# Spacing out the indirect scatter and gather DMAs on the GpSimd queue with a small dummy instruction, plus its buffer and semaphore

A Trainium2 kernel in raw Bass, reviewed for correctness before it was run.

## The reference

~~~python
import numpy as np
import jax
import jax.numpy as jnp
def _softmax(x, axis=-1):
    return jax.nn.softmax(x, axis=axis)
def _gelu(x):
    return jax.nn.gelu(x, approximate=True)
def _silu(x):
    return jax.nn.silu(x)
def _sigmoid(x):
    return jax.nn.sigmoid(x)
def _layernorm(x, axis=-1, eps=1e-05):
    m = jnp.mean(x, axis=axis, keepdims=True)
    v = jnp.var(x, axis=axis, keepdims=True)
    return (x - m) / jnp.sqrt(v + eps)
def _scatter_add(tgt, idx, src, axis=0):
    return tgt.at[idx].add(src)
def _segment_sum(src, seg, n):
    return jax.ops.segment_sum(src, seg, n)
kernel_name = 'mk_vit_tower_d1_tok_img256_r4_34f72c'
def setup_inputs(seed: int=0):
    np.random.seed(seed)
    _w = jnp.asarray
    def _rec_inputs():
        import jax
        import jax.numpy as jnp
        _rk = jax.random.key(seed)
        x = -0.000392918 + 0.999932 * jax.random.normal(jax.random.fold_in(_rk, 1), (16, 1, 128, 512), jnp.float32)
        return x
    x = _rec_inputs()
    def _L0_tok_setup():
        import jax, jax.numpy as jnp
        import numpy as np
        PATCH = 8
        EMBED = 64
        N_MELS = 128
        N_FRAMES = 512
        BATCH = 64
        NUM_PATCHES = N_MELS // PATCH * (N_FRAMES // PATCH)
        key = jax.random.key(seed)
        k1, k2, k3, k4 = jax.random.split(key, 4)
        x = jax.random.normal(k1, (BATCH, 1, N_MELS, N_FRAMES), dtype=jnp.float32)
        W = jax.random.normal(k2, (EMBED, PATCH * PATCH), dtype=jnp.float32) * (1.0 / np.sqrt(PATCH * PATCH))
        b = jax.random.normal(k3, (EMBED,), dtype=jnp.float32) * 0.01
        pos_embed = jax.random.normal(k4, (1, NUM_PATCHES, EMBED), dtype=jnp.float32) * 0.02
        return {'x': x, 'W': W, 'b': b, 'pos_embed': pos_embed}
    _L0_tok_all = _L0_tok_setup()
    _L0_tok_in = {k: v for k, v in _L0_tok_all.items() if k in ('W', 'b', 'pos_embed')}
    del _L0_tok_all
    def _L0_attn_setup():
        import jax, jax.numpy as jnp
        import numpy as np
        IN_C = 64
        KEY_C = 64
        VAL_C = 64
        HEADS = 8
        key = jax.random.key(seed)
        ks = jax.random.split(key, 9)
        s = 0.02
        return {'x': jax.random.normal(ks[0], (4, 2048, IN_C), dtype=jnp.float32), 'Wk': jax.random.normal(ks[1], (KEY_C, IN_C), dtype=jnp.float32) * s, 'bk': jax.random.normal(ks[2], (KEY_C,), dtype=jnp.float32) * s, 'Wq': jax.random.normal(ks[3], (KEY_C, IN_C), dtype=jnp.float32) * s, 'bq': jax.random.normal(ks[4], (KEY_C,), dtype=jnp.float32) * s, 'Wv': jax.random.normal(ks[5], (VAL_C, IN_C), dtype=jnp.float32) * s, 'bv': jax.random.normal(ks[6], (VAL_C,), dtype=jnp.float32) * s, 'Wr': jax.random.normal(ks[7], (IN_C, VAL_C), dtype=jnp.float32) * s, 'br': jax.random.normal(ks[8], (IN_C,), dtype=jnp.float32) * s}
    _L0_attn_all = _L0_attn_setup()
    _L0_attn_in = {k: v for k, v in _L0_attn_all.items() if k in ('Wk', 'bk', 'Wq', 'bq', 'Wv', 'bv', 'Wr', 'br')}
    del _L0_attn_all
    def _L0_ffn_setup():
        import jax, jax.numpy as jnp
        import numpy as np
        D_MODEL = 64
        N_EXPERTS = 16
        HIDDEN = 128
        SCALE = 0.02
        key = jax.random.key(seed)
        ks = jax.random.split(key, 5)
        x = jax.random.normal(ks[0], (4, 2048, D_MODEL), dtype=jnp.float32)
        gate_w = jax.random.normal(ks[1], (D_MODEL, N_EXPERTS), dtype=jnp.float32) * SCALE
        gate_b = jnp.zeros((N_EXPERTS,), dtype=jnp.float32)
        w1 = jax.random.normal(ks[2], (N_EXPERTS, D_MODEL, HIDDEN), dtype=jnp.float32) * SCALE
        w2 = jax.random.normal(ks[3], (N_EXPERTS, D_MODEL, HIDDEN), dtype=jnp.float32) * SCALE
        w3 = jax.random.normal(ks[4], (N_EXPERTS, HIDDEN, D_MODEL), dtype=jnp.float32) * SCALE
        return {'x': x, 'gate_w': gate_w, 'gate_b': gate_b, 'w1': w1, 'w2': w2, 'w3': w3}
    _L0_ffn_all = _L0_ffn_setup()
    _L0_ffn_in = {k: v for k, v in _L0_ffn_all.items() if k in ('gate_w', 'gate_b', 'w1', 'w2', 'w3')}
    del _L0_ffn_all
    return {'x': x, 'L0_tok_W': _L0_tok_in['W'], 'L0_tok_b': _L0_tok_in['b'], 'L0_tok_pos_embed': _L0_tok_in['pos_embed'], 'L0_attn_Wk': _L0_attn_in['Wk'], 'L0_attn_bk': _L0_attn_in['bk'], 'L0_attn_Wq': _L0_attn_in['Wq'], 'L0_attn_bq': _L0_attn_in['bq'], 'L0_attn_Wv': _L0_attn_in['Wv'], 'L0_attn_bv': _L0_attn_in['bv'], 'L0_attn_Wr': _L0_attn_in['Wr'], 'L0_attn_br': _L0_attn_in['br'], 'L0_ffn_gate_w': _L0_ffn_in['gate_w'], 'L0_ffn_gate_b': _L0_ffn_in['gate_b'], 'L0_ffn_w1': _L0_ffn_in['w1'], 'L0_ffn_w2': _L0_ffn_in['w2'], 'L0_ffn_w3': _L0_ffn_in['w3']}
def reference(x, L0_tok_W, L0_tok_b, L0_tok_pos_embed, L0_attn_Wk, L0_attn_bk, L0_attn_Wq, L0_attn_bq, L0_attn_Wv, L0_attn_bv, L0_attn_Wr, L0_attn_br, L0_ffn_gate_w, L0_ffn_gate_b, L0_ffn_w1, L0_ffn_w2, L0_ffn_w3):
    import jax
    import jax.numpy as jnp
    def _L0_tok_ref(x, W, b, pos_embed):
        import jax, jax.numpy as jnp
        import numpy as np
        PATCH = 8
        EMBED = 64
        N_MELS = 128
        N_FRAMES = 512
        BATCH = 64
        NUM_PATCHES = N_MELS // PATCH * (N_FRAMES // PATCH)
        B = x.shape[0]
        mp, fp = (N_MELS // PATCH, N_FRAMES // PATCH)
        xs = x[:, 0]
        patches = xs.reshape(B, mp, PATCH, fp, PATCH).transpose(0, 1, 3, 2, 4).reshape(B, mp * fp, PATCH * PATCH)
        emb = jnp.einsum('bnk,ek->bne', patches, W) + b
        return emb + pos_embed
    def _L0_attn_ref(x, Wk, bk, Wq, bq, Wv, bv, Wr, br):
        import jax, jax.numpy as jnp
        import numpy as np
        IN_C = 64
        KEY_C = 64
        VAL_C = 64
        HEADS = 8
        n, N, c = x.shape
        xi = x.reshape(n, c, N)
        K = jnp.einsum('oc,ncs->nos', Wk, xi) + bk[None, :, None]
        Q = jnp.einsum('oc,ncs->nos', Wq, xi) + bq[None, :, None]
        V = jnp.einsum('oc,ncs->nos', Wv, xi) + bv[None, :, None]
        dk = KEY_C // HEADS
        dv = VAL_C // HEADS
        Kh = K.reshape(n, HEADS, dk, N)
        Qh = Q.reshape(n, HEADS, dk, N)
        Vh = V.reshape(n, HEADS, dv, N)
        Kh = jax.nn.softmax(Kh, axis=3)
        Qh = jax.nn.softmax(Qh, axis=2)
        ctx = jnp.einsum('nhks,nhvs->nhkv', Kh, Vh)
        att = jnp.einsum('nhkv,nhks->nhvs', ctx, Qh)
        agg = att.reshape(n, VAL_C, N)
        rep = jnp.einsum('ov,nvs->nos', Wr, agg) + br[None, :, None]
        out = rep + xi
        return jnp.transpose(out, (0, 2, 1))
    def _L0_ffn_ref(x, gate_w, gate_b, w1, w2, w3):
        import jax, jax.numpy as jnp
        import numpy as np
        D_MODEL = 64
        N_EXPERTS = 16
        HIDDEN = 128
        SCALE = 0.02
        n_experts = w1.shape[0]
        logits = jnp.einsum('bsd,de->bse', x, gate_w) + gate_b
        probs = jax.nn.softmax(logits, axis=-1)
        top_probs, top_idx = jax.lax.top_k(probs, 2)
        top_probs = top_probs / jnp.sum(top_probs, axis=-1, keepdims=True)
        dispatch = jnp.sum(jax.nn.one_hot(top_idx, n_experts, dtype=x.dtype) * top_probs[..., None], axis=-2)
        h1 = jnp.einsum('bsd,edh->bseh', x, w1)
        h2 = jnp.einsum('bsd,edh->bseh', x, w2)
        hidden = jax.nn.silu(h1) * h2
        expert_out = jnp.einsum('bseh,eho->bseo', hidden, w3)
        return jnp.einsum('bseo,bse->bso', expert_out, dispatch)
    h = _L0_tok_ref(x, L0_tok_W, L0_tok_b, L0_tok_pos_embed)
    h = h + _L0_attn_ref(_layernorm(h, axis=-1), L0_attn_Wk, L0_attn_bk, L0_attn_Wq, L0_attn_bq, L0_attn_Wv, L0_attn_bv, L0_attn_Wr, L0_attn_br)
    h = h + _L0_ffn_ref(_layernorm(h, axis=-1), L0_ffn_gate_w, L0_ffn_gate_b, L0_ffn_w1, L0_ffn_w2, L0_ffn_w3)
    return h
_drawn_inputs = setup_inputs
def setup_inputs(seed=0):
    import zlib
    import numpy as np
    out = dict(_drawn_inputs(seed))
    spreads = {'L0_ffn_gate_b': (0.0, 0.8)}
    factors = {'L0_tok_b': 6.007,
     'L0_tok_pos_embed': 2.849,
     'L0_attn_Wk': 8.0,
     'L0_attn_bk': 8.0,
     'L0_attn_Wq': 8.0,
     'L0_attn_bq': 8.0,
     'L0_attn_Wv': 8.0,
     'L0_attn_bv': 8.0,
     'L0_attn_Wr': 8.0,
     'L0_attn_br': 4.265,
     'L0_ffn_gate_w': 8.0,
     'L0_ffn_w1': 8.0,
     'L0_ffn_w2': 8.0,
     'L0_ffn_w3': 8.0}
    for name, (base, spread) in spreads.items():
        noise = np.random.default_rng([zlib.crc32(name.encode()), seed]).standard_normal(out[name].shape)
        drawn = base * np.exp(spread * noise) if base else spread * noise
        out[name] = jnp.asarray(drawn.astype(out[name].dtype))
    for name, factor in factors.items():
        out[name] = (out[name] * factor).astype(out[name].dtype)
    return out
~~~

## The kernel before

This version passed the check below.

Parts that the change does not touch are left out, as marked.

~~~python
from contextlib import ExitStack
import concourse.bass as bass
from concourse import mybir
F32 = mybir.dt.float32
F32R = mybir.dt.float32r
BF16 = mybir.dt.bfloat16
U32 = mybir.dt.uint32
ACT = mybir.ActivationFunctionType
ALU = mybir.AluOpType
AX_X = mybir.AxisListType.X
P = 128
IMAGES, MELS, FRAMES = 16, 128, 512
PATCH = 8
E = 64
TOKENS = (MELS // PATCH) * (FRAMES // PATCH)
HEAD = 8
HEADS2 = P // HEAD
EXPERTS, HIDDEN = 16, 128
EPS = 1e-5
PAIRS = IMAGES // 2
BLOCKS = TOKENS // P
COLS = 2 * BLOCKS
GROUP = 4
GROUPS = 12
TILES = GROUP * GROUPS
assert TILES * P >= 2 * 2 * TOKENS + (EXPERTS - 1) * (P - 1)
SLOTS = TILES * P
MIXW = E + 1
ATT = ((0, 3), (3, 6), (6, 8))
BIG = 3.0e38
ROOT = E ** -0.5
ROUNDS = 3
MAGIC = float(2 ** 23)
STEPS = 12
EMBED = (0, 1)
NORM1, MEAN = 2, 3
KEYS, KTURN, QUERIES, VALUES = 4, 5, 6, 7
CONTEXT, QTURN, ATTEND, NORM2 = 8, 9, 10, 11
LOGITS, RANK, BASE, OWNER = 12, 13, 14, 15
LAST_STEP = 15
LAG, SCATTER = 23, 15
def gather_from(m):
    return (45, 39, 38)[max(0, m - (PAIRS - 3))]
def sum_steps(m):
    return gather_from(m) + 4, gather_from(m) + 7
SPAN = STEPS * (PAIRS - 1) + sum_steps(PAIRS - 1)[1] + 1
GROUPS_ALL = GROUPS * PAIRS
def vit_kernel(nc, x, tok_w, tok_b, pos, wk, bk, wq, bq, wv, bv, wr, br, gate_w, gate_b, w1, w2, w3, out):
    xi_dram = nc.dram_tensor("xi_scratch", (2, 2, TOKENS, E), F32, kind="Internal").ap()
    rows_dram = [nc.dram_tensor(f"rows_scratch{n}", (SLOTS, 2 * E), F32, kind="Internal").ap() for n in range(3)]
    y_dram = [nc.dram_tensor(f"y_scratch{n}", (SLOTS, E), F32, kind="Internal").ap() for n in range(3)]
    with ExitStack() as ctx:
        def sb(name, shape, dt=F32):
            return ctx.enter_context(nc.sbuf_tensor(name, shape, dt))
        def bank(name, width=512):
            return ctx.enter_context(nc.psum_tensor(name, [P, width], F32))
        def sem(name):
            return ctx.enter_context(nc.semaphore(name))
        ident = sb("ident", [P, P])
        ones = sb("ones", [P, P])
        ones_r = sb("ones_r", [P, P], F32R)
        ones_b = sb("ones_b", [P, P], BF16)
        before_f = sb("before_f", [P, P])
        before_b = sb("before_b", [P, P], BF16)
        head_mask = sb("head_mask", [P, P])
        image_mask = sb("image_mask", [P, 2])
        block_mask = sb("block_mask", [P, BLOCKS])
        rev_id = sb("rev_id", [P, EXPERTS])
        tile_id = sb("tile_id", [EXPERTS, TILES])
        upto = sb("upto", [EXPERTS, EXPERTS])
        earlier = sb("earlier", [EXPERTS, COLS, EXPERTS])
        tok_in = sb("tok_in", [E, E])
        tok_mean = sb("tok_mean", [P, PATCH])
        w_patch = sb("w_patch", [P, PATCH, BLOCKS, E])
        w_mean = sb("w_mean", [P, PATCH, BLOCKS, 2])
        pos_in = sb("pos_in", [P, BLOCKS, E])
        emb_bias = sb("emb_bias", [P, E])
        pos_mean = sb("pos_mean", [P, BLOCKS])
        proj_k = sb("proj_k", [P, P])
        proj_qv = sb("proj_qv", [P, 2, P])
        wr_cols = sb("wr_cols", [P, 2, MIXW])
        wr_mean = sb("wr_mean", [P, 1])
        turn_cols = sb("turn_cols", [P, 2, MIXW])
        br_in = sb("br_in", [P, E])
        br_mean = sb("br_mean", [P, 1])
        br_cols = sb("br_cols", [P, 2, MIXW])
        k_bias = sb("k_bias", [P, 1])
        qv_bias = sb("qv_bias", [P, 2, 2, P], F32R)
        gate_in = sb("gate_in", [P, EXPERTS])
        gate_cols = sb("gate_cols", [P, 2, EXPERTS])
        gate_bias = sb("gate_bias", [P, EXPERTS])
        w_hi = sb("w_hi", [P, EXPERTS, 2, HIDDEN], F32R)
        w_lo = sb("w_lo", [P, EXPERTS, 2, HIDDEN], F32R)
        w3_sb = sb("w3_sb", [P, EXPERTS, E])
        x_in = sb("x_in", [P, 2, FRAMES])
        x_cols = sb("x_cols", [P, PATCH, P])
        squares = sb("squares", [P, 2 * BLOCKS * E])
        mean_emb = sb("mean_emb", [P, 2, BLOCKS])
        ssq1 = sb("ssq1", [P, 2, BLOCKS])
        rough = [sb(f"rough{n}", [P, COLS]) for n in range(2)]
        halved = [sb(f"halved{n}", [P, COLS]) for n in range(2)]
        squared = [sb(f"squared{n}", [P, COLS]) for n in range(2)]
        rstd1 = sb("rstd1", [P, 2, BLOCKS])
        xi = sb("xi", [P, 2, BLOCKS, E])
        base = sb("base", [P, BLOCKS, 2, E])
        hx = sb("hx", [P, TOKENS])
        kmax = sb("kmax", [P, 1])
        kmax_b = sb("kmax_b", [P, 1])
        kshift = sb("kshift", [P, 1])
        kexp = sb("kexp", [P, TOKENS])
        ksum = sb("ksum", [P, 1])
        kinv = sb("kinv", [P, 1])
        kT = sb("kT", [P, BLOCKS, P])
        vals = sb("vals", [P, BLOCKS, P])
        qmax = sb("qmax", [P, BLOCKS, HEADS2])
        qs = sb("qs", [P, BLOCKS, P])
        qsum = sb("qsum", [P, BLOCKS * HEADS2])
        qinv = sb("qinv", [P, BLOCKS * HEADS2])
        ctxT = sb("ctxT", [P, P])
        mix = sb("mix", [P, 2 * MIXW])
        qsT = kexp
        RING = 4
        tok_spread = kT[0:E, :, :]
        tok_w_all = vals[:, 0:4, :].rearrange("p t (a e) -> p (t a) e", e=E)
        proj_in = vals[0:E, 4:8, :].rearrange("p t (d e) -> p t d e", e=E)
        qv_bias_in = qs[0:1, 0:4, :].rearrange("p (j n) c -> p j n c", n=2)
        qv_hi = qs[0:1, 4:8, :].rearrange("p (j n) c -> p j n c", n=2).bitcast(F32R)
        h2 = [sb(f"h2_{n}", [P, BLOCKS, 2, E]) for n in range(RING)]
        mean_all = [sb(f"mean_all{n}", [P, BLOCKS, 2]) for n in range(RING)]
        ssq2 = sb("ssq2", [P, COLS])
        rstd2 = sb("rstd2", [P, COLS])
        z = sb("z", [P, BLOCKS, 2, E])
        z_parts = [sb(f"z_parts{n}", [P, BLOCKS, 2, 2, E], F32R) for n in range(2)]
        zT = squares
        logits = sb("logits", [P, COLS, EXPERTS])
        top = [sb(f"top{n}", [P, COLS]) for n in range(2)]
        at_top = sb("at_top", [P, COLS, EXPERTS])
        first = sb("first", [P, COLS])
        hot = [sb(f"hot{n}", [P, COLS, EXPERTS]) for n in range(2)]
        others = sb("others", [P, COLS, EXPERTS])
        hot_b = sb("hot_b", [P, COLS, EXPERTS], BF16)
        hot_sum = sb("hot_sum", [P, EXPERTS])
        margin = sb("margin", [P, COLS])
        odds = sb("odds", [P, COLS])
        odds_sum = sb("odds_sum", [P, COLS])
        gate = [[sb(f"gate{n}_{r}", [P, COLS]) for r in range(2)] for n in range(RING)]
        filled = sb("filled", [EXPERTS, 1])
        rounded = sb("rounded", [EXPERTS, 1])
        tiles = sb("tiles", [EXPERTS, 1])
        tiles_all = sb("tiles_all", [EXPERTS, P])
        ends = sb("ends", [EXPERTS, 1])
        past = sb("past", [EXPERTS, TILES])
        owner = [sb(f"owner{n}", [1, TILES], U32) for n in range(3)]
        placed = [sb(f"placed{r}", [P, COLS, EXPERTS]) for r in range(2)]
        place_f = sb("place_f", [P, 2, COLS])
        place = [sb(f"place{n}", [P, 2, COLS], U32) for n in range(RING)]
        rows = [sb(f"rows{n}", [P, GROUP, 2, E]) for n in range(3)]
        rowsT = [sb(f"rowsT{n}", [P, GROUP * P], F32R) for n in range(2)]
        tanh = sb("tanh", [P, GROUP, HIDDEN])
        twice = sb("twice", [P, GROUP, HIDDEN])
        hid = [sb(f"hid{n}", [P, GROUP, HIDDEN]) for n in range(2)]
        hidT = [sb(f"hidT{n}", [P, GROUP * P]) for n in range(2)]
        y = [sb(f"y{n}", [P, GROUP, E]) for n in range(2)]
        sums = sb("sums", [P, 4, TOKENS])
        w12_in = sums[:, :, :].rearrange("p a (e n h) -> p (a e) n h", n=2, h=HIDDEN)
        y_of = [sums[:, r, :].rearrange("p (t b e) -> p t b e", b=2, e=E) for r in range(2)]
        part = sums[:, 2, :].rearrange("p (t b e) -> p t b e", b=2, e=E)
        result = sums[:, 3, :].rearrange("p (t b e) -> p t b e", b=2, e=E)
        zeros = tanh
        turn_ps = bank("turn_ps")
        h_ps = bank("h_ps", 1024)
        hidT_ps = bank("hidT_ps")
        y_ps = bank("y_ps")
        wide_ps = bank("wide_ps", 1024)
        side_ps = bank("side_ps")
        names = """const_ready tok_in_done tok_spread_done tok_turned tok_centered w_patch_done pos_loaded pos_done
            small_in proj_turned weights_done experts_in experts_hi experts_ready rows_cleared rows_zeroed
            x_turned emb_ps_ready mean_ps_ready mean_emb_ready squared1 ssq1_ready root1_step rstd1_ready
            xi_ready base_ready xi_stored hx_in k_ps_ready kmax_ready kmax_b_ready kshift_ready k_exp
            kT_ps_ready kT_ready qv_ps_ready qmax_ready q_shifted v_ready q_exp qsum_ready qinv_ready
            q_ready ctx_ps_ready ctx_ready mix_ps_ready kinv_ready mix_scaled qT_ps_ready qsT_ready
            att_ps_ready h2_ready mean_ready squared2 ssq2_ready root2_step rstd2_ready z_ready z_hi_ready z_split
            zT_ps_ready zT_ready logits_ps_ready logits_ready picked hot_ready hot_sum_ready margin_ready odds_ready
            odds_sum_ready gate_ready gates_ready rank_ps_ready tiles_ready tiles_spread base_ps_ready ends_ready
            past_ready owner_ps_ready owner_ready ranked place_summed place_ready
            rowsT_ps_ready rowsT_ready h_done tanh_done twice_done hid_done hidT_ps_ready hidT_ready y_done y_ready
            part_ready gated_ready result_ready result_out""".split()
        S = {n: sem(n) for n in names}
        x_loaded = sem("x_loaded")
        scattered = [sem(f"scattered{n}") for n in range(3)]
        rows_in = [sem(f"rows_in{n}") for n in range(3)]
        y_stored = [sem(f"y_stored{n}") for n in range(2)]
        gathered = [sem(f"gathered{n}") for n in range(2)]
        block = ctx.enter_context(nc.Block())
        CONSTS = 15
        WEIGHTS = 7 + 6 + 2 + 2 + 10 + 2 + 1 + 2 + 3
        SMALL_DMAS = 8 + 2 + 1 + 8 + 2 + 1
        def steps_at(s):
            for m in range(PAIRS):
                k = s - STEPS * m
                if 0 <= k <= LAST_STEP:
                    yield m, k
        def sums_at(s):
            for m in range(PAIRS):
                for h in range(2):
                    if s == STEPS * m + sum_steps(m)[h]:
                        yield m, h
        def wait(eng, name, count):
            if count > 0:
                eng.wait_ge(S[name], count)
        def wait_on(eng, signal, count):
            if count > 0:
                eng.wait_ge(signal, count)
        def part_of(n):
            t0, t1 = ATT[n]
            src = (wide_ps[:, 0:512], wide_ps[:, 512:1024], side_ps[:, :])[n]
            return slice(t0, t1), src[:, 0:(t1 - t0) * 2 * MIXW].rearrange("p (t b e) -> p t b e", b=2, e=MIXW)
        @block.sync
        def _(sp):
            def small(dst, src, signal="small_in"):
                sp.dma_start(dst, src).then_inc(S[signal], 16)
            def load_x(m):
                wait(sp, "x_turned", m)
                for b in range(2):
                    for par in range(2):
                        src = x[2 * m + b, 0].rearrange("(t i2) f -> t i2 f", i2=2 * PATCH)[:, par * PATCH:(par + 1) * PATCH, :]
                        sp.dma_start(x_in[b * E:(b + 1) * E, par, :], src).then_inc(x_loaded, 16)
            def move_xi(m):
                wait(sp, "att_ps_ready", 3 * m)
                for b in range(2):
                    wait(sp, "xi_ready", 2 * m + b + 1)
                    sp.dma_start(xi_dram[m % 2, b].rearrange("(t s) e -> s t e", s=P), xi[:, b, :, :]).then_inc(S["xi_stored"], 16)
                wait(sp, "xi_stored", 32 * (m + 1))
                for b in range(2):
                    sp.dma_start(hx[b * E:(b + 1) * E, :],
                                 xi_dram[m % 2, b].rearrange("(c r) e -> c (r e)", r=TOKENS // E)).then_inc(S["hx_in"], 16)
            def load_rows(g):
                m, i = divmod(g, GROUPS)
                wait_on(sp, scattered[m % 3], 16 * 2 * COLS * (m // 3 + 1))
                wait(sp, "rowsT_ps_ready", g - 2)
                src = rows_dram[m % 3][i * GROUP * P:(i + 1) * GROUP * P, :].rearrange("(j s) (n e) -> s j n e", s=P, n=2)
                sp.dma_start(rows[g % 3][:, :, :, :], src).then_inc(rows_in[g % 3], 16)
            def store_y(g):
                m, i = divmod(g, GROUPS)
                if i == 0 and m >= 3:
                    for h in range(2):
                        wait_on(sp, gathered[h], 16 * COLS * (m - 2))
                wait(sp, "y_ready", g + 1)
                dst = y_dram[m % 3][i * GROUP * P:(i + 1) * GROUP * P, :].rearrange("(j s) e -> s j e", s=P)
                sp.dma_start(dst, y[g % 2][:, :, :]).then_inc(y_stored[g % 2], 16)
            def store_result(m, h):
                wait(sp, "result_ready", 2 * m + h + 1)
                for b in range(2):
                    t0 = h * BLOCKS // 2
                    dst = out[2 * m + b, t0 * P:(t0 + BLOCKS // 2) * P, :].rearrange("(t s) e -> s t e", s=P)
                    sp.dma_start(dst, result[:, t0:t0 + BLOCKS // 2, b, :]).then_inc(S["result_out"], 16)
            small(tok_in[:, :], tok_w, "tok_in_done")
            load_x(0)
            small(pos_in[:, :, :], pos[0].rearrange("(t s) e -> s t e", s=P), "pos_loaded")
            small(emb_bias[:, :], tok_b.partition_broadcast(P), "pos_loaded")
            for n, w in enumerate((wk, wq, wv, wr)):
                for d in range(2):
                    small(proj_in[:, n, d, :], w)
            for d in range(2):
                small(k_bias[d * E:(d + 1) * E, :], bk.unsqueeze(1))
            small(br_in[:, :], br.partition_broadcast(P))
            for n, bias in enumerate((bq, bv)):
                for j in range(2):
                    for d in range(2):
                        small(qv_bias_in[0:1, j, n, d * E:(d + 1) * E], bias.unsqueeze(0))
            for d in range(2):
                small(gate_in[d * E:(d + 1) * E, :], gate_w)
            small(gate_bias[:, :], gate_b.partition_broadcast(P))
            for n, w in enumerate((w1, w2)):
                for d in range(2):
                    small(w12_in[d * E:(d + 1) * E, :, n, :], w.rearrange("e d h -> d e h"), "experts_in")
            small(w3_sb[:, :, :], w3.rearrange("e h d -> h e d"), "experts_in")
            for s in range(SPAN):
                g = s - LAG
                if 0 <= g + 2 < GROUPS_ALL:
                    load_rows(g + 2)
                if 0 <= g - 2 < GROUPS_ALL:
                    store_y(g - 2)
                for m, k in steps_at(s):
                    if k == 1 and m + 1 < PAIRS:
                        load_x(m + 1)
                    if k == MEAN:
                        move_xi(m)
                    if k == MEAN and m == 0:
                        wait(sp, "rows_cleared", 1)
                        for n in range(3):
                            small(rows_dram[n].rearrange("(s r) e -> s (r e)", s=P).rearrange("s (i c) -> s i c", c=GROUP * HIDDEN),
                                  zeros[:, :, :].rearrange("p j h -> p (j h)").unsqueeze(1).broadcast_to([P, SLOTS * 2 * E // P // (GROUP * HIDDEN), GROUP * HIDDEN]),
                                  "rows_zeroed")
                for m, h in sums_at(s):
                    store_result(m, h)
            sp.wait_ge(S["result_out"], 16 * 4 * PAIRS)
            sp.wait_ge(S["rows_zeroed"], 16 * 3)
        @block.gpsimd
        def _(pool):
            gp = nc.gpsimd
            def ready(mm):
                mm.then_inc(S["const_ready"], 1)
            ready(gp.memset(ident[:, :], 0.0))
            ready(gp.memset(ones[:, :], 1.0))
            ready(gp.memset(head_mask[:, :], 1.0))
            ready(gp.memset(block_mask[:, :], 1.0))
            ready(gp.memset(image_mask[:, :], 1.0))
            gp.memset(zeros[:, :, :], 0.0).then_inc(S["rows_cleared"], 1)
            pool.wait_ge(S["const_ready"], 5)
            ready(gp.affine_select(out=ident[:, :], in_=ident[:, :], compare_op=ALU.not_equal, fill=1.0,
                                   base=0, pattern=[[-1, P]], channel_multiplier=1))
            hm = head_mask[:, :].rearrange("p (g j) -> p g j", j=HEAD)
            ready(gp.affine_select(out=hm, in_=hm, compare_op=ALU.is_ge, fill=0.0,
                                   base=0, pattern=[[-HEAD, HEADS2], [0, HEAD]], channel_multiplier=1))
            bm = block_mask[:, :]
            ready(gp.affine_select(out=image_mask[:, 0:1], in_=image_mask[:, 0:1], compare_op=ALU.is_ge, fill=0.0,
                                   base=E - 1, pattern=[[0, 1]], channel_multiplier=-1))
            ready(gp.affine_select(out=image_mask[:, 1:2], in_=image_mask[:, 1:2], compare_op=ALU.is_ge, fill=0.0,
                                   base=-E, pattern=[[0, 1]], channel_multiplier=1))
            pool.wait_ge(S["const_ready"], 9)
            ready(gp.affine_select(out=hm, in_=hm, compare_op=ALU.is_ge, fill=0.0,
                                   base=HEAD - 1, pattern=[[HEAD, HEADS2], [0, HEAD]], channel_multiplier=-1))
            pool.wait_ge(S["const_ready"], 10)
            ready(gp.tensor_tensor(bm, hm[:, 0:BLOCKS, 0], hm[:, BLOCKS:HEADS2, 0], ALU.add))
            ready(gp.iota(rev_id[:, :], [[-1, EXPERTS]], base=EXPERTS, channel_multiplier=0, allow_small_or_imprecise_dtypes=True))
            ready(gp.iota(tile_id[:, :], [[1, TILES]], base=0, channel_multiplier=0, allow_small_or_imprecise_dtypes=True))
            ready(gp.affine_select(out=before_f[:, :], in_=ones[:, :], compare_op=ALU.is_ge, fill=0.0,
                                   base=-1, pattern=[[1, P]], channel_multiplier=-1))
            ready(gp.affine_select(out=upto[:, :], in_=ones[0:EXPERTS, 0:EXPERTS], compare_op=ALU.is_ge, fill=0.0,
                                   base=0, pattern=[[1, EXPERTS]], channel_multiplier=-1))
            def split_experts():
                pool.wait_ge(S["experts_in"], 16 * 5)
                for i in range(4):
                    part_of_all = slice(i * EXPERTS // 4, (i + 1) * EXPERTS // 4)
                    gp.tensor_copy(w_hi[:, part_of_all, :, :], w12_in[:, part_of_all, :, :]).then_inc(S["experts_hi"], 1)
                    pool.wait_ge(S["experts_hi"], i + 1)
                    gp.tensor_tensor(w_lo[:, part_of_all, :, :], w12_in[:, part_of_all, :, :], w_hi[:, part_of_all, :, :].bitcast(F32),
                                     ALU.subtract).then_inc(S["experts_ready"], 1)
            def scatter(m, j):
                n = m % 3
                if j == 0:
                    wait(pool, "place_ready", m + 1)
                    wait(pool, "z_split", m + 1)
                    if m >= 3:
                        wait(pool, "rowsT_ps_ready", GROUPS * (m - 2))
                    else:
                        pool.wait_ge(S["rows_zeroed"], 16 * 3)
                for r in range(2):
                    gp.indirect_dma_start(rows_dram[n], bass.IndirectOffsetOnAxis(ap=place[m % RING][:, r, j:j + 1], axis=0),
                                          z_parts[m % 2][:, j // 2, j % 2, :, :].rearrange("p n e -> p (n e)").bitcast(F32),
                                          None).then_inc(scattered[n], 16)
            def gather(m, j):
                h = j // BLOCKS
                if j == 0:
                    for n in range(2):
                        wait_on(pool, y_stored[n], 16 * GROUPS // 2 * (m + 1))
                if j % BLOCKS == 0:
                    wait(pool, "part_ready", 2 * m + h - 1)
                    wait(pool, "gated_ready", 2 * m + h - 1)
                for r in range(2):
                    gp.indirect_dma_start(y_of[r][:, j // 2, j % 2, :], None, y_dram[m % 3],
                                          bass.IndirectOffsetOnAxis(ap=place[m % RING][:, r, j:j + 1], axis=0)).then_inc(gathered[h], 16)
            def columns_at(s, first):
                for m in range(PAIRS):
                    for j in range(COLS):
                        if STEPS * m + first(m) + j * STEPS // 2 // COLS == s:
                            yield m, j
            split_experts()
            for s in range(SPAN):
                if 0 <= s - LAG < GROUPS_ALL:
                    wait(pool, "rowsT_ps_ready", s - LAG + 1)
                for m, j in columns_at(s, lambda m: SCATTER):
                    scatter(m, j)
                for m, j in columns_at(s, gather_from):
                    gather(m, j)
        @block.scalar
        def _(act):
            sc = nc.scalar
            def turn_x(m):
                wait_on(act, x_loaded, 64 * (m + 1))
                wait(act, "mean_ps_ready", m)
                sc.activation(x_cols[:, :, :].rearrange("p j (r f) -> p r f j", r=2),
                              x_in[:, :, :].rearrange("p r (f j) -> p r f j", j=PATCH), ACT.Copy).then_inc(S["x_turned"], 1)
            def attend(m, k):
                if k == NORM1:
                    wait(act, "logits_ps_ready", m)
                    for b in range(2):
                        wait(act, "emb_ps_ready", 2 * m + b + 1)
                        sc.activation(squares[:, b * 512:(b + 1) * 512], wide_ps[:, b * 512:(b + 1) * 512],
                                      ACT.Square, scale=ROOT).then_inc(S["squared1"], 1)
                if k == MEAN:
                    wait(act, "h2_ready", 3 * m)
                    for b in range(2):
                        wait(act, "xi_ready", 2 * m + b + 1)
                        sc.activation(base[:, :, b, :], wide_ps[:, b * 512:(b + 1) * 512].rearrange("p (t e) -> p t e", e=E),
                                      ACT.Copy).then_inc(S["base_ready"], 1)
                if k == KTURN:
                    wait(act, "kshift_ready", m + 1)
                    wait(act, "att_ps_ready", 3 * m)
                    wait(act, "kinv_ready", m)
                    sc.activation(kexp[:, :], wide_ps[:, :], ACT.Exp, bias=kshift[:, 0:1], accum_out=ksum[:, 0:1]).then_inc(S["k_exp"], 1)
                if k == QUERIES:
                    wait(act, "kT_ps_ready", m + 1)
                    wait(act, "ctx_ps_ready", m)
                    sc.activation(kT[:, :, :].rearrange("p t c -> p (t c)"), wide_ps[:, :], ACT.Copy).then_inc(S["kT_ready"], 1)
                if k in (QUERIES, VALUES):
                    for r in ((0, 1), (2, 3))[k - QUERIES]:
                        wait(act, "q_shifted", 4 * m + r + 1)
                        wait(act, "ctx_ps_ready", m)
                        src = wide_ps[:, r % 2 * 512:(r % 2 + 1) * 512].rearrange("p (t n c) -> p t n c", t=2, n=2)
                        sc.activation(vals[:, 2 * r:2 * r + 2, :], src[:, :, 1, :], ACT.Copy).then_inc(S["v_ready"], 1)
                if k == VALUES:
                    wait(act, "q_shifted", 4 * m + 4)
                    sc.activation(qs[:, :, :], qs[:, :, :], ACT.Exp).then_inc(S["q_exp"], 1)
                if k == QTURN:
                    wait(act, "qT_ps_ready", m + 1)
                    sc.activation(qsT[:, :], wide_ps[:, :], ACT.Copy).then_inc(S["qsT_ready"], 1)
                if k == ATTEND:
                    wait(act, "h2_ready", 3 * m + 3)
                    wait(act, "ssq1_ready", m + 1)
                    sc.activation(squares[:, :], h2[m % RING][:, :, :, :].rearrange("p t b e -> p (t b e)"), ACT.Square,
                                  scale=ROOT).then_inc(S["squared2"], 1)
                if k == NORM2:
                    wait(act, "zT_ps_ready", m + 1)
                    sc.activation(zT[:, :], wide_ps[:, :], ACT.Copy).then_inc(S["zT_ready"], 1)
                if k == LOGITS:
                    wait(act, "z_ready", m + 1)
                    if m >= 2:
                        wait_on(act, scattered[(m - 2) % 3], 16 * 2 * COLS * ((m - 2) // 3 + 1))
                    sc.activation(z_parts[m % 2][:, :, :, 0, :], z[:, :, :, :], ACT.Copy).then_inc(S["z_hi_ready"], 1)
                if k == RANK:
                    wait(act, "margin_ready", m + 1)
                    wait(act, "gates_ready", m)
                    sc.activation(odds[:, :], margin[:, :], ACT.Exp).then_inc(S["odds_ready"], 1)
            def turn(g):
                wait(act, "rowsT_ps_ready", g + 1)
                wait(act, "h_done", g - 1)
                sc.activation(rowsT[g % 2][:, :], turn_ps[:, :], ACT.Copy).then_inc(S["rowsT_ready"], 1)
            def activate(g):
                wait(act, "h_done", g + 1)
                wait(act, "twice_done", g)
                if g == 0:
                    act.wait_ge(S["rows_zeroed"], 16 * 3)
                sc.activation(tanh[:, :, :], h_ps[:, :].rearrange("p (j n h) -> p j n h", j=GROUP, n=2)[:, :, 0, :],
                              ACT.Tanh, scale=0.5).then_inc(S["tanh_done"], 1)
            def copy_hidT(g):
                wait(act, "hidT_ps_ready", g + 1)
                wait(act, "y_done", g - 1)
                sc.activation(hidT[g % 2][:, :], hidT_ps[:, :], ACT.Copy).then_inc(S["hidT_ready"], 1)
            def copy_y(g):
                wait(act, "y_done", g + 1)
                wait_on(act, y_stored[g % 2], 16 * (g // 2))
                sc.activation(y[g % 2][:, :, :].rearrange("p j e -> p (j e)"), y_ps[:, 0:GROUP * E], ACT.Copy).then_inc(S["y_ready"], 1)
            def weigh(m, h):
                wait_on(act, gathered[h], 16 * COLS * (m + 1))
                wait(act, "gated_ready", 2 * m + h - 1)
                for j in range(h * BLOCKS, (h + 1) * BLOCKS):
                    mm = sc.activation(part[:, j // 2, j % 2, :], y_of[0][:, j // 2, j % 2, :], ACT.Identity,
                                       bias=mean_all[m % RING][:, j // 2, j % 2:j % 2 + 1], scale=gate[m % RING][0][:, j:j + 1])
                mm.then_inc(S["part_ready"], 1)
            turn_x(0)
            for s in range(SPAN):
                g = s - LAG
                if 0 <= g - 2 < GROUPS_ALL:
                    copy_y(g - 2)
                if 0 <= g < GROUPS_ALL:
                    activate(g)
                if 0 <= g - 1 < GROUPS_ALL:
                    copy_hidT(g - 1)
                if 0 <= g + 1 < GROUPS_ALL:
                    turn(g + 1)
                for m, k in steps_at(s):
                    attend(m, k)
                    if k == STEPS - 1 and m + 1 < PAIRS:
                        turn_x(m + 1)
                for m, h in sums_at(s):
                    weigh(m, h)
        @block.vector
        def _(dve):
            ve = nc.vector
            def setup_first():
                dve.wait_ge(S["tok_in_done"], 16)
                ve.tensor_copy(tok_spread[:, :, :].rearrange("e j (r i) -> e j r i", i=PATCH),
                               tok_in[:, :].rearrange("e (i j) -> e j i", j=PATCH).unsqueeze(2).broadcast_to([E, PATCH, P // PATCH, PATCH])
                               ).then_inc(S["tok_spread_done"], 1)
                dve.wait_ge(S["tok_turned"], 1)
                src = side_ps[:, :].rearrange("p (j e) -> p j e", e=E)
                ve.tensor_reduce(tok_mean[:, :], src, AX_X, ALU.add).then_inc(S["tok_centered"], 1)
                dve.wait_ge(S["tok_centered"], 1)
                ve.tensor_scalar(tok_mean[:, :], tok_mean[:, :], 1.0 / E, None, ALU.mult).then_inc(S["tok_centered"], 1)
                dve.wait_ge(S["tok_centered"], 2)
                ve.tensor_tensor(tok_w_all[:, :, :], src, tok_mean[:, :].unsqueeze(2).broadcast_to([P, PATCH, E]),
                                 ALU.subtract).then_inc(S["tok_centered"], 1)
                dve.wait_ge(S["tok_centered"], 3)
                dve.wait_ge(S["const_ready"], CONSTS)
                for t in range(BLOCKS):
                    ve.tensor_scalar(w_patch[:, :, t, :], tok_w_all[:, :, :], block_mask[:, t:t + 1], None,
                                     ALU.mult).then_inc(S["w_patch_done"], 1)
# ... lines 500 to 580 left out
            def attend(m, k):
# ... lines 582 to 633 left out
                if k == ATTEND:
                    if m >= RING:
                        wait(dve, "result_ready", 2 * (m - RING) + 2)
                        wait(dve, "part_ready", 2 * (m - RING) + 2)
                    for n in range(3):
                        blocks, src = part_of(n)
# ... lines 640 to 698 left out
            def weights(m):
# ... lines 700 to 702 left out
                if m >= RING:
                    wait(dve, "gated_ready", 2 * (m - RING) + 2)
                ve.reciprocal(gate[m % RING][0][:, :], odds_sum[:, :]).then_inc(S["gate_ready"], 1)
                wait(dve, "gate_ready", m + 1)
# ... lines 707 to 718 left out
            def find_ends(m):
# ... lines 720 to 733 left out
                if m >= RING:
                    wait(dve, "result_ready", 2 * (m - RING) + 2)
                ve.tensor_copy(place[m % RING][:, :, :], place_f[:, :, :]).then_inc(S["place_ready"], 1)
            def find_owners(m):
# ... lines 738 to 750 left out
            def sum_up(m, h):
                n = m % RING
                blocks = slice(h * BLOCKS // 2, (h + 1) * BLOCKS // 2)
                wait(dve, "part_ready", 2 * m + h + 1)
                wait_on(dve, gathered[h], 16 * COLS * (m + 1))
                wait(dve, "result_out", 64 * m)
                for j in range(h * BLOCKS, (h + 1) * BLOCKS):
                    mm = ve.scalar_tensor_tensor(result[:, j // 2, j % 2, :], y_of[1][:, j // 2, j % 2, :], gate[n][1][:, j:j + 1],
                                                 part[:, j // 2, j % 2, :], ALU.mult, ALU.add)
                mm.then_inc(S["gated_ready"], 1)
                wait(dve, "gated_ready", 2 * m + h + 1)
                ve.tensor_tensor(result[:, blocks], result[:, blocks], h2[n][:, blocks], ALU.add).then_inc(S["result_ready"], 1)
            setup_first()
            for s in range(SPAN):
# ... lines 765 to 951 left out
_INS = ["x", "L0_tok_W", "L0_tok_b", "L0_tok_pos_embed", "L0_attn_Wk", "L0_attn_bk", "L0_attn_Wq", "L0_attn_bq",
        "L0_attn_Wv", "L0_attn_bv", "L0_attn_Wr", "L0_attn_br", "L0_ffn_gate_w", "L0_ffn_gate_b",
        "L0_ffn_w1", "L0_ffn_w2", "L0_ffn_w3"]
def kernel(**inputs):
# ... lines 956 to 960 left out
    for name in _INS:
        a = np.ascontiguousarray(inputs[name])
        arrays[f"in_{name}"] = a
        args.append(nc.dram_tensor(f"in_{name}", a.shape, mybir.dt.from_np(a.dtype), kind="ExternalInput").ap())
    out = nc.dram_tensor("out_0", (IMAGES, TOKENS, E), F32, kind="ExternalOutput").ap()
# ... lines 966 to 969 left out
~~~

## The change

The GpSimd program issues the indirect DMAs that scatter normalised token rows to expert slots and gather expert outputs back. The change puts a short memset of a private buffer `idle` after each of these DMAs, so that their descriptors reach the shared DMA engines less densely and other transfers can run between them. Each memset waits for the previous one through a new semaphore `idled`, which keeps writes to `idle` ordered. The data path itself is meant to stay as it was.

~~~diff
--- before.py
+++ after.py
@@ -153,8 +153,9 @@
         owner = [sb(f"owner{n}", [1, TILES], U32) for n in range(3)]
         placed = [sb(f"placed{r}", [P, COLS, EXPERTS]) for r in range(2)]
         place_f = sb("place_f", [P, 2, COLS])
         place = [sb(f"place{n}", [P, 2, COLS], U32) for n in range(RING)]
+        idle = sb("idle", [P, 192])
         rows = [sb(f"rows{n}", [P, GROUP, 2, E]) for n in range(3)]
         rowsT = [sb(f"rowsT{n}", [P, GROUP * P], F32R) for n in range(2)]
         tanh = sb("tanh", [P, GROUP, HIDDEN])
         twice = sb("twice", [P, GROUP, HIDDEN])
@@ -183,9 +184,9 @@
             zT_ps_ready zT_ready logits_ps_ready logits_ready picked hot_ready hot_sum_ready margin_ready odds_ready
             odds_sum_ready gate_ready gates_ready rank_ps_ready tiles_ready tiles_spread base_ps_ready ends_ready
             past_ready owner_ps_ready owner_ready ranked place_summed place_ready
             rowsT_ps_ready rowsT_ready h_done tanh_done twice_done hid_done hidT_ps_ready hidT_ready y_done y_ready
-            part_ready gated_ready result_ready result_out""".split()
+            part_ready gated_ready result_ready result_out idled""".split()
         S = {n: sem(n) for n in names}
         x_loaded = sem("x_loaded")
         scattered = [sem(f"scattered{n}") for n in range(3)]
         rows_in = [sem(f"rows_in{n}") for n in range(3)]
@@ -349,8 +350,9 @@
                 for r in range(2):
                     gp.indirect_dma_start(rows_dram[n], bass.IndirectOffsetOnAxis(ap=place[m % RING][:, r, j:j + 1], axis=0),
                                           z_parts[m % 2][:, j // 2, j % 2, :, :].rearrange("p n e -> p (n e)").bitcast(F32),
                                           None).then_inc(scattered[n], 16)
+                    pause()
             def gather(m, j):
                 h = j // BLOCKS
                 if j == 0:
                     for n in range(2):
@@ -360,13 +362,19 @@
                     wait(pool, "gated_ready", 2 * m + h - 1)
                 for r in range(2):
                     gp.indirect_dma_start(y_of[r][:, j // 2, j % 2, :], None, y_dram[m % 3],
                                           bass.IndirectOffsetOnAxis(ap=place[m % RING][:, r, j:j + 1], axis=0)).then_inc(gathered[h], 16)
+                    pause()
             def columns_at(s, first):
                 for m in range(PAIRS):
                     for j in range(COLS):
                         if STEPS * m + first(m) + j * STEPS // 2 // COLS == s:
                             yield m, j
+            def pause():
+                wait(pool, "idled", pauses[0])
+                gp.memset(idle[:, :], 0.0).then_inc(S["idled"], 1)
+                pauses[0] += 1
+            pauses = [0]
             split_experts()
             for s in range(SPAN):
                 if 0 <= s - LAG < GROUPS_ALL:
                     wait(pool, "rowsT_ps_ready", s - LAG + 1)
~~~

## The check

The check is the build for the chip, then a run in the instruction-level simulator with its race detector on. The run must end, and the outputs must be finite and agree with the reference within bounds. The ways it can end:

A. it passes
B. a data race: two accesses to the same memory (SBUF, PSUM or DRAM) that nothing orders, a PSUM bank conflict among them
C. a semaphore race: a wait that different increments can meet, or an increment or clear that is not ordered with a wait and can change what the wait sees
D. deadlock or hang: instructions wait on each other for ever, whether the build finds the cycle, the simulator stops, or the run times out
E. NaN or inf turns up in an output or on the way
F. wrong values: finite, but they differ from the reference by more than the check allows
G. a read of memory that was never written or still holds another tile's data, or an access out of bounds
H. the build refuses the kernel: no space, an operand or instruction that the hardware rules do not allow, or a check of the builder such as low-precision accumulation
I. the chip stops the program with an error

## The review, before the run

**The new buffer.** `idle = sb("idle", [P, 192])` is touched only by `gp.memset(idle[:, :], 0.0)`. Nothing reads it and no view aliases it, so the only possible hazard is a memset against the previous memset. Program order alone does not order two Pool instructions, but `wait(pool, "idled", pauses[0])` stands before each memset. Pause n (from 0) waits for n, and exactly n memsets have been issued by then, each attaching `.then_inc(S["idled"], 1)`. Pause 0 skips the wait because `wait` emits nothing for a count of 0, and there is no earlier write. Write-after-write is closed.

**Counts on `idled`.** Per pair, `scatter` runs for 16 columns with two values of `r`, giving 32 pauses, and `gather` gives 32 more. Over 8 pairs that is 512 pauses. The last wait is for 511 and the final value is 512. Other semaphores already go higher: `gathered[h]` reaches 16·16·8 = 2048. Only the Pool increments `idled`, one at a time, and each wait asks for all increments issued so far. No other increment can meet it, and nothing clears it.

**Deadlock.** A pause waits only on an earlier Pool memset, and that memset waits on nothing outside the Pool. It therefore adds no edge from another engine into the Pool, and no other engine waits on `idled`. The existing waits keep their places and values: `place_ready`, `z_split`, `rowsT_ps_ready`, `rows_zeroed`, `y_stored`, `part_ready` and `gated_ready`. The Pool runs later, but a delay cannot create a cycle among counting waits whose order is unchanged.

**Shifted timing against buffer reuse.** This is the place that deserves the least trust, since slower issue could uncover an ordering that held only by luck.
- `place[m % RING]` is rewritten for m+4 after `result_ready` of m. That follows `gathered`, so the gather's offset read has ended.
- `z_parts[m % 2]` is rewritten after `scattered[(m - 2) % 3]` reaches its full count of 512 per use.
- `rows_dram[m % 3]` is scattered again only after `wait(pool, "rowsT_ps_ready", GROUPS * (m - 2))`. It is read only after the full `scattered` count.
- `y_of` is overwritten only after `part_ready` and `gated_ready` reach 2m+h−1, which are the two readers of pair m−1 in the same half.
- `y_dram[m % 3]` is overwritten after both `gathered[h]` reach 256·(m−2), which means pair m−3 is done.
- `y_stored` cannot be filled early by a later store. `copy_y` waits for `16 * (g // 2)`, so stores of one parity follow each other.

Each of these is a semaphore edge, not a timing assumption.

**Increment targets.** The `.then_inc` on each DMA still belongs to the DMA, and `pause()` is a separate call after it. The `scattered` and `gathered` totals do not change.

**Space.** Summing every `sb` line gives about 199.4 KB per partition before and 200.2 KB after, because `idle` adds 768 bytes. The SBUF page of the Trainium skill leaves about 208 KiB (roughly 213 KB) after the DMA scratch. Padding of some 130 tensors to 32 bytes adds at most a few KB, so it fits. 768 is a multiple of 64, so the alignment of `rows` and later buffers is unchanged. PSUM is untouched. There are about 109 named semaphores against the 256 on the core, of which some are reserved.

**Python scoping.** `scatter` and `gather` call `pause` before its `def` appears, but they run only in the `for s in range(SPAN)` loop. By then both `def pause` and `pauses = [0]` have executed. `pauses[0] += 1` mutates a list, so no `nonlocal` is needed. `"idled"` is in `names`.

**Instruction legality.** A Pool memset of fp32 in SBUF is the same form as `gp.memset(ident[:, :], 0.0)`, on 128 partitions and in bounds. PSUM is not involved.

**Numerics and uninitialised reads.** No value on the data path changes, and `idle` is never read. The cost is 512 short serial memsets, which is far from a run-time limit.

Chances: A 95%, B 1.5%, C 0.5%, D 1%, E 0.2%, F 0.5%, G 0.3%, H 0.8%, I 0.2%.

Forecast: A

## The result

The version passed the check. It also gave the right result on a Trainium2 chip.

## An earlier try

An earlier version of this change failed with a data race:

~~~text
RaceCondition: Single-core race (core 0)
WRITE(idle) without proper synchronization with prior op WRITE(idle) which is Pool instruction #31, but this WRITE is only synchronized with Pool instructions through #28.
Prior Instruction I-767 :  PL Memset out=[dt.float32@idle_set:[[192, 128], [1, 192]]] mode=Const constant=0 
Current Instruction I-771 :  PL Memset out=[dt.float32@idle_set:[[192, 128], [1, 192]]] mode=Const constant=0 
~~~

From that version to this one:

~~~diff
--- before.py
+++ after.py
@@ -179,19 +179,19 @@
             x_turned emb_ps_ready mean_ps_ready mean_emb_ready squared1 ssq1_ready root1_step rstd1_ready
             xi_ready base_ready xi_stored hx_in k_ps_ready kmax_ready kmax_b_ready kshift_ready k_exp
             kT_ps_ready kT_ready qv_ps_ready qmax_ready q_shifted v_ready q_exp qsum_ready qinv_ready
             q_ready ctx_ps_ready ctx_ready mix_ps_ready kinv_ready mix_scaled qT_ps_ready qsT_ready
             att_ps_ready h2_ready mean_ready squared2 ssq2_ready root2_step rstd2_ready z_ready z_hi_ready z_split
             zT_ps_ready zT_ready logits_ps_ready logits_ready picked hot_ready hot_sum_ready margin_ready odds_ready
             odds_sum_ready gate_ready gates_ready rank_ps_ready tiles_ready tiles_spread base_ps_ready ends_ready
             past_ready owner_ps_ready owner_ready ranked place_summed place_ready
             rowsT_ps_ready rowsT_ready h_done tanh_done twice_done hid_done hidT_ps_ready hidT_ready y_done y_ready
-            part_ready gated_ready result_ready result_out""".split()
+            part_ready gated_ready result_ready result_out idled""".split()
         S = {n: sem(n) for n in names}
         x_loaded = sem("x_loaded")
         scattered = [sem(f"scattered{n}") for n in range(3)]
         rows_in = [sem(f"rows_in{n}") for n in range(3)]
         y_stored = [sem(f"y_stored{n}") for n in range(2)]
         gathered = [sem(f"gathered{n}") for n in range(2)]
         block = ctx.enter_context(nc.Block())
         CONSTS = 15
         WEIGHTS = 7 + 6 + 2 + 2 + 10 + 2 + 1 + 2 + 3
@@ -364,19 +364,22 @@
                     gp.indirect_dma_start(y_of[r][:, j // 2, j % 2, :], None, y_dram[m % 3],
                                           bass.IndirectOffsetOnAxis(ap=place[m % RING][:, r, j:j + 1], axis=0)).then_inc(gathered[h], 16)
                     pause()
             def columns_at(s, first):
                 for m in range(PAIRS):
                     for j in range(COLS):
                         if STEPS * m + first(m) + j * STEPS // 2 // COLS == s:
                             yield m, j
             def pause():
-                gp.memset(idle[:, :], 0.0)
+                wait(pool, "idled", pauses[0])
+                gp.memset(idle[:, :], 0.0).then_inc(S["idled"], 1)
+                pauses[0] += 1
+            pauses = [0]
             split_experts()
             for s in range(SPAN):
                 if 0 <= s - LAG < GROUPS_ALL:
                     wait(pool, "rowsT_ps_ready", s - LAG + 1)
                 for m, j in columns_at(s, lambda m: SCATTER):
                     scatter(m, j)
                 for m, j in columns_at(s, gather_from):
                     gather(m, j)
         @block.scalar
~~~

## Why

The risky place is the buffer that every pause writes. `idle = sb("idle", [P, 192])` is one allocation, and every pause runs `gp.memset(idle[:, :], 0.0)` over all of it. Two successive memsets are therefore a write after a write on the same bytes, issued by one engine.

The earlier try shows that program order on that engine does not settle this for the check. Its `pause` was the bare memset, and it failed with `WRITE(idle) without proper synchronization with prior op WRITE(idle) which is Pool instruction #31, but this WRITE is only synchronized with Pool instructions through #28.` Both instructions printed there are `PL Memset` over the same `idle` pattern. The printed step from that version to this one changes only the semaphore name, the wait, the increment and the counter. Those lines decide the outcome.

The counting holds as follows. Number the pauses from 0.
- Pause n runs `wait(pool, "idled", pauses[0])` with `pauses[0]` equal to n, then a memset with `.then_inc(S["idled"], 1)`, then `pauses[0] += 1`.
- Before pause n exactly n memsets have been issued, and each adds 1 on completion. A value of n therefore means that all of them have finished.
- Pause 0 emits no wait, since `wait` tests `if count > 0:`. No earlier write to `idle` exists.
- A pair issues 16 columns × 2 scatters and 16 columns × 2 gathers, so 64 pauses. Eight pairs give 512, and the last wait is for 511.

No other engine increments, waits on or clears `idled`, so no foreign increment can meet the wait. The wait also cannot hang. In the Pool program it stands after the memsets it needs, and those memsets wait on no other engine.

Small slips would break this (not run):
- Waiting for n−1 would leave the newest memset unordered, which is the earlier fault again.
- Moving `pauses[0] += 1` above the wait would make pause 0 wait for 1. The memset that gives that 1 comes after the wait on the same queue, so the Pool would stand there for ever.
- Hanging the increment on `const_ready` or another existing name would leave `idled` at 0, so the wait of pause 1 for 1 could never be met.

The second risk is that, on a chip, slower DMA issue could expose an ordering that held only by timing. The reuse points shown rest on counts. `scattered[m % 3]` must reach `16 * 2 * COLS * (m // 3 + 1)` before `load_rows` reads. The `part_ready` and `gated_ready` waits stand before `y_of` is written again. `place[m % RING]` is rewritten only after `wait(dve, "result_ready", 2 * (m - RING) + 2)`. The `.then_inc` of each DMA stays on the DMA, since `pause()` is a separate call after it, so these totals do not move.

The extra 768 bytes per partition fit, because the build accepted them. `idle` is never read, so no value depends on it.

The evidence does not settle whether the pauses make room for other transfers or change the run time, since no timing is printed. It also does not show that the unordered memsets of the earlier try would have harmed an output. Both write the same zeros to a buffer that nobody reads.

## On a chip

The printed result says this version also gave the right result on a Trainium2 chip, so correctness there is shown for what was run. What stays open is speed: no timing is shown, and the Trainium skill's page "SBUF — State Buffer" says that GpSimd and VectorE operations in 2-port modes lock each other out of a shared port pair, so 512 memsets could delay either engine.

## The review in hindsight

The forecast of A was right. The step that decided it was the first one: the review saw that only another memset could conflict with a memset, said that "Program order alone does not order two Pool instructions", and then matched the wait to the increments pause by pause. The earlier try failed at exactly that spot, with two writes to `idle`, where the wait and increment were absent.

The totals it gave, 64 pauses per pair, 512 in all and a last wait of 511, follow from the code. It named timing shifts as the place of least trust, while the earlier try points to the write-after-write on `idle`. It had already closed that hazard.

One small gap remains. For `z_parts` it cited the wait on `scattered[(m - 2) % 3]`, which the ScalarE code shows for the high half. The writer of the other half is in lines left out, so that closure is partial.

## What to carry to other kernels

When a dummy or delay instruction is added to a queue, treat its scratch buffer like any other: under this check, repeated writes to the same bytes of one buffer from the Pool queue need a completion wait or an explicit drain that orders them, even though one engine issues both and even if nobody reads the result. Count the wait against the increments from the first trip, where a wait for zero must be skipped or already true. The Trainium skill's page "GPSIMD Engine Reference" says that consecutive Pool instructions are not a barrier between its cores, so where a Pool instruction reads partitions that another core wrote, a wait on the producing instruction's semaphore is what gives the order. In these memsets each core rewrites its own partitions, so that page does not show that the unordered form would fail on a chip.
